# A change to a kernel

A Trainium2 kernel in Tile. Each change is traced through the code before it is run; then its result is given, and at the end why.

## The reference

~~~python
import numpy as np
import jax
import jax.numpy as jnp
def _softmax(x, axis=-1):
    return jax.nn.softmax(x, axis=axis)
def _gelu(x):
    return jax.nn.gelu(x, approximate=True)
def _silu(x):
    return jax.nn.silu(x)
def _sigmoid(x):
    return jax.nn.sigmoid(x)
def _layernorm(x, axis=-1, eps=1e-05):
    m = jnp.mean(x, axis=axis, keepdims=True)
    v = jnp.var(x, axis=axis, keepdims=True)
    return (x - m) / jnp.sqrt(v + eps)
def _scatter_add(tgt, idx, src, axis=0):
    return tgt.at[idx].add(src)
def _segment_sum(src, seg, n):
    return jax.ops.segment_sum(src, seg, n)
kernel_name = 'mk_macaron_d1_jaxref_r4_5a853a'
def setup_inputs(seed: int=0):
    np.random.seed(seed)
    _w = jnp.asarray
    def _L0_attn_setup():
        import jax, jax.numpy as jnp
        import numpy as np
        B, S, D, H = (2, 512, 256, 16)
        HD = D // H
        key = jax.random.key(seed)
        ks = jax.random.split(key, 5)
        return {'x': jax.random.normal(ks[0], (B, S, D), dtype=jnp.float32), 'qkv_w': jax.random.normal(ks[1], (3 * D, D), dtype=jnp.float32) * (1.0 / np.sqrt(D)), 'qkv_b': jax.random.normal(ks[2], (3 * D,), dtype=jnp.float32) * 0.02, 'proj_w': jax.random.normal(ks[3], (D, D), dtype=jnp.float32) * (1.0 / np.sqrt(D)), 'proj_b': jax.random.normal(ks[4], (D,), dtype=jnp.float32) * 0.02}
    _L0_attn_in = _L0_attn_setup()
    def _L0_ffn_setup():
        import jax, jax.numpy as jnp
        import numpy as np
        TOP_K = 4
        CAP_FACTOR = 4
        def swiglu(x, w1, w2, w3):
            return jax.nn.silu(x @ w1) * (x @ w3) @ w2
        key = jax.random.key(seed)
        ks = jax.random.split(key, 8)
        B, S, D, H, E = (2, 512, 256, 128, 32)
        Hs = 2 * H
        sd = lambda *sh: 1.0 / np.sqrt(sh[-2])
        x = jax.random.normal(ks[0], (B, S, D), dtype=jnp.float32)
        Wg = jax.random.normal(ks[1], (D, E), dtype=jnp.float32) * (1.0 / np.sqrt(D))
        W1 = jax.random.normal(ks[2], (E, D, H), dtype=jnp.float32) * (1.0 / np.sqrt(D))
        W3 = jax.random.normal(ks[3], (E, D, H), dtype=jnp.float32) * (1.0 / np.sqrt(D))
        W2 = jax.random.normal(ks[4], (E, H, D), dtype=jnp.float32) * (1.0 / np.sqrt(H))
        Ws1 = jax.random.normal(ks[5], (D, Hs), dtype=jnp.float32) * (1.0 / np.sqrt(D))
        Ws3 = jax.random.normal(ks[6], (D, Hs), dtype=jnp.float32) * (1.0 / np.sqrt(D))
        Ws2 = jax.random.normal(ks[7], (Hs, D), dtype=jnp.float32) * (1.0 / np.sqrt(Hs))
        return {'x': x, 'Wg': Wg, 'W1': W1, 'W2': W2, 'W3': W3, 'Ws1': Ws1, 'Ws2': Ws2, 'Ws3': Ws3}
    _L0_ffn_in = _L0_ffn_setup()
    _d = {'L0_attn_x': _L0_attn_in['x'], 'L0_attn_qkv_w': _L0_attn_in['qkv_w'], 'L0_attn_qkv_b': _L0_attn_in['qkv_b'], 'L0_attn_proj_w': _L0_attn_in['proj_w'], 'L0_attn_proj_b': _L0_attn_in['proj_b'], 'L0_ffn_Wg': _L0_ffn_in['Wg'], 'L0_ffn_W1': _L0_ffn_in['W1'], 'L0_ffn_W2': _L0_ffn_in['W2'], 'L0_ffn_W3': _L0_ffn_in['W3'], 'L0_ffn_Ws1': _L0_ffn_in['Ws1'], 'L0_ffn_Ws2': _L0_ffn_in['Ws2'], 'L0_ffn_Ws3': _L0_ffn_in['Ws3']}
    _x0 = _d['L0_attn_x']
    _d['L0_attn_x'] = jax.random.normal(jax.random.fold_in(jax.random.key(seed), 1), (1, 4096, 256), dtype=_x0.dtype)
    del _x0
    return _d
def reference(L0_attn_x, L0_attn_qkv_w, L0_attn_qkv_b, L0_attn_proj_w, L0_attn_proj_b, L0_ffn_Wg, L0_ffn_W1, L0_ffn_W2, L0_ffn_W3, L0_ffn_Ws1, L0_ffn_Ws2, L0_ffn_Ws3):
    def _L0_attn_ref(x, qkv_w, qkv_b, proj_w, proj_b):
        import jax, jax.numpy as jnp
        import numpy as np
        B, S, D, H = (2, 512, 256, 16)
        HD = D // H
        b, s, d = x.shape
        qkv = jnp.einsum('bsd,ed->bse', x, qkv_w) + qkv_b
        qkv = qkv.reshape(b, s, 3, H, HD)
        q = jnp.transpose(qkv[:, :, 0], (0, 2, 1, 3))
        k = jnp.transpose(qkv[:, :, 1], (0, 2, 1, 3))
        v = jnp.transpose(qkv[:, :, 2], (0, 2, 1, 3))
        scale = 1.0 / jnp.sqrt(jnp.asarray(HD, dtype=x.dtype))
        scores = jnp.einsum('bhqe,bhke->bhqk', q, k) * scale
        attn = jax.nn.softmax(scores, axis=-1)
        out = jnp.einsum('bhqk,bhke->bhqe', attn, v)
        out = jnp.transpose(out, (0, 2, 1, 3)).reshape(b, s, d)
        out = jnp.einsum('bsd,ed->bse', out, proj_w) + proj_b
        return out
    def _L0_ffn_ref(x, Wg, W1, W2, W3, Ws1, Ws2, Ws3):
        import jax, jax.numpy as jnp
        import numpy as np
        TOP_K = 4
        CAP_FACTOR = 4
        def swiglu(x, w1, w2, w3):
            return jax.nn.silu(x @ w1) * (x @ w3) @ w2
        B, S, D = x.shape
        E = Wg.shape[1]
        T = B * S
        xf = x.reshape(T, D)
        scores = jax.nn.softmax(xf @ Wg, axis=-1)
        weights, indices = jax.lax.top_k(scores, TOP_K)
        P = T * TOP_K
        pair_expert = indices.reshape(-1)
        pair_token = jnp.repeat(jnp.arange(T), TOP_K)
        pair_weight = weights.reshape(-1).astype(xf.dtype)
        C = CAP_FACTOR * P // E
        y = jnp.zeros_like(xf)
        for e in range(E):
            pos = jnp.nonzero(pair_expert == e, size=C, fill_value=P)[0]
            valid = pos < P
            safe = jnp.minimum(pos, P - 1)
            tok = jnp.where(valid, pair_token[safe], 0)
            w = jnp.where(valid, pair_weight[safe], 0.0)
            xg = xf[tok]
            out = swiglu(xg, W1[e], W2[e], W3[e]) * w[:, None]
            y = y.at[tok].add(out)
        z = swiglu(xf, Ws1, Ws2, Ws3)
        return (y + z).reshape(B, S, D)
    x = L0_attn_x
    x = x + 0.5 * _L0_ffn_ref(_layernorm(x, axis=-1), L0_ffn_Wg, L0_ffn_W1, L0_ffn_W2, L0_ffn_W3, L0_ffn_Ws1, L0_ffn_Ws2, L0_ffn_Ws3)
    x = x + _L0_attn_ref(_layernorm(x, axis=-1), L0_attn_qkv_w, L0_attn_qkv_b, L0_attn_proj_w, L0_attn_proj_b)
    x = x + 0.5 * _L0_ffn_ref(_layernorm(x, axis=-1), L0_ffn_Wg, L0_ffn_W1, L0_ffn_W2, L0_ffn_W3, L0_ffn_Ws1, L0_ffn_Ws2, L0_ffn_Ws3)
    return x
_drawn_inputs = setup_inputs
def setup_inputs(seed=0):
    import zlib
    import numpy as np
    out = dict(_drawn_inputs(seed))
    spreads = {}
    factors = {'L0_attn_proj_b': 3.162}
    for name, (base, spread) in spreads.items():
        noise = np.random.default_rng([zlib.crc32(name.encode()), seed]).standard_normal(out[name].shape)
        drawn = base * np.exp(spread * noise) if base else spread * noise
        out[name] = jnp.asarray(drawn.astype(out[name].dtype))
    for name, factor in factors.items():
        out[name] = (out[name] * factor).astype(out[name].dtype)
    return out
~~~

## The kernel

This version passes the check below. Parts that the changes do not touch are left out, as marked.

~~~python
from contextlib import ExitStack
import concourse.bass as bass
import concourse.tile as tile
from concourse import mybir
from concourse._compat import with_exitstack
from concourse.bass_isa import ReduceOp
from concourse.masks import make_identity, make_upper_triangular
F32 = mybir.dt.float32
I32 = mybir.dt.int32
U32 = mybir.dt.uint32
AF = mybir.ActivationFunctionType
ALU = mybir.AluOpType
AX = mybir.AxisListType
PSUM = bass.MemoryType.PSUM
DRAM = bass.MemoryType.DRAM
P = 128
T = 4096
D = 256
NT = T // P
NC = D // P
EPS = 1e-5
NH = 16
HD = 16
HP = 32
NG = NH * HP // P
HG = NH // NG
HV = HD + 1
QB = 512
QT = QB // P
NQB = T // QB
SCALE = 0.25
SAFE = 60.0
E = 32
K = 4
H = 128
HS = 256
CAP = 4 * T * K // E
S0 = 512
LOW = 256
BO = 128
NOV = 24
NOVMAX = 112
NSLOT = E * S0 + NOVMAX * BO
CLEARED = E * S0 + NOV * BO
PIECES = 24
RW = D + 2 * K
KR = K + 1
BIG = float(1 << 20)
ORDERED = {getattr(mybir.EngineType, n) for n in ("PE", "Activation", "DVE", "SP")}
# ... lines 50 to 64 left out
):
    nc = tc.nc
    const = ctx.enter_context(tc.tile_pool(name="const", bufs=1))
    dram = ctx.enter_context(tc.tile_pool(name="dram", bufs=1, space=DRAM))
    x_in = x.rearrange("b (t p) d -> p (b t) d", p=P)
    x_out = out.rearrange("b (t p) d -> p (b t) d", p=P)
    xgs = [dram.tile([NSLOT + P, RW], F32, name=f"xg{i}") for i in range(2)]
    ys = dram.tile([NSLOT + T * KR, D], F32, name="ys")
    by_token = ys[NSLOT:, :].rearrange("(t p k) d -> p t k d", p=P, k=KR)
    x1 = dram.tile([T, D], F32, name="x1")
    x1_at = x1[:].rearrange("(t p) d -> p t d", p=P)
    qd = dram.tile([NQB, NG, P, QB], F32, name="qd")
    ident = const.tile([P, P], F32, name="ident")
    make_identity(nc, ident[:])
    before = const.tile([P, P], F32, name="before")
    make_upper_triangular(nc, before[:], val=1.0, diag=False)
    ones = const.tile([P, P], F32, name="ones")
    nc.gpsimd.memset(ones[:], 1.0)
    def iota(name, shape, pattern, base, step):
        t = const.tile(shape, F32, name=name)
        nc.gpsimd.iota(
            t[:], pattern, base=base, channel_multiplier=step, allow_small_or_imprecise_dtypes=True
        )
        return t
# ... lines 89 to 93 left out
    first = const.tile([P, E], F32, name="first")
    nc.vector.tensor_scalar(first[:], iota_e[:], float(S0), None, ALU.mult)
    zeros = const.tile([P, RW], F32, name="zeros")
    nc.vector.memset(zeros[:], 0.0)
    wg_sb = const.tile([P, NC, E], F32, name="wg_sb")
    nc.scalar.dma_start(wg_sb[:], wg.rearrange("(c p) e -> p c e", p=P))
    ws13_sb = const.tile([P, NC, 2 * HS], F32, name="ws13_sb")
    nc.scalar.dma_start(ws13_sb[:], ws13.rearrange("(c p) h -> p c h", p=P))
    ws2_sb = const.tile([P, HS // P, D], F32, name="ws2_sb")
    nc.scalar.dma_start(ws2_sb[:], ws2.rearrange("(c p) d -> p c d", p=P))
    wproj_sb = const.tile([P, NG // 2, D], F32, name="wproj_sb")
# ... lines 105 to 111 left out
    bqk_sb = const.tile([P, 2 * NG], F32, name="bqk_sb")
    nc.scalar.dma_start(bqk_sb[:], bqk)
    def normalize(pool, xt, xn, n, on_act=False):
        mv = pool.tile([P, n, 2], F32, tag="mv", name="mv")
        for i in range(n):
            st = pool.tile([P, 6], F32, tag="st", name="st")
            nc.vector.bn_stats(st[:], xt[:, i, :])
            nc.vector.bn_aggr(mv[:, i, :], st[:])
        ve = pool.tile([P, n], F32, tag="ve", name="ve")
        nc.vector.tensor_scalar(ve[:], mv[:, :, 1], EPS, None, ALU.add)
        r = pool.tile([P, n], F32, tag="r", name="r")
        r2 = pool.tile([P, n], F32, tag="r2", name="r2")
# ... lines 124 to 129 left out
        for _ in range(3):
# ... lines 131 to 145 left out
    def turned(pm, xn, n, xT, copy):
        for c in range(NC):
            for i0 in range(0, n, QT):
                tp = pm.tile([P, QB], F32, tag="m", name="tp")
                for i in range(QT):
                    nc.tensor.transpose(
                        tp[:, i * P : (i + 1) * P], xn[i0 + i][:, c * P : (c + 1) * P], ident[:]
                    )
                copy(xT[:, c, i0 * P : (i0 + QT) * P], tp[:])
                yield
    class Layer:
        def __init__(self, index, keep, n, copy):
            self.index, self.n, self.copy = index, n, copy
            self.xg = xgs[index]
            self.nch = NT // n
            self.wk = keep.tile([P, NT, K], F32, name=f"wk{index}")
            self.sidx = keep.tile([P, NT, K], I32, name=f"sidx{index}")
            for name, m in (("count", E), ("held", E), ("total", 1), ("shift", E)):
                t = keep.tile([P, m], F32, name=f"{name}{index}")
                nc.vector.memset(t[:], 0.0)
                setattr(self, name, t)
            self.given = keep.tile([P, 3, self.nch, E], F32, name=f"given{index}")
        def route(self, ch, xt, pool, pm):
# ... lines 169 to 172 left out
            def tile(shape, name, dtype=F32, bufs=1):
                return pool.tile(shape, dtype, tag=name, name=name, bufs=bufs)
            def over_e(a):
                return a.unsqueeze(2).to_broadcast(shape)
            def over_t(a):
                return a.unsqueeze(1).to_broadcast(shape)
            xr = tile([P, n, RW], "xr", bufs=3 if self.index == 0 else 2)
            xT = tile([P, NC, n * P], "xT", bufs=self.nch if self.index == 0 else 1)
# ... lines 181 to 185 left out
            lg = pm.tile([P, n, E], F32, tag="m", name="lg")
# ... lines 187 to 226 left out
            pos_ps = pm.tile([P, 2, n, E], F32, tag="m", name="pos_ps")
# ... lines 228 to 268 left out
            over = tile(shape, "over")
# ... lines 270 to 308 left out
        def shared(self, ch, xt, xT, pool, pm):
            nh = HS // P
            for i0 in range(0, self.n, QT):
                hT = pool.tile([P, nh, QB], F32, tag="shT", name="shT")
                for hc in range(nh):
                    u = pool.tile([P, QB], F32, tag="u", name="u")
                    for j in range(2):
                        ps = pm.tile([P, QB], F32, tag="m", name="sh_ps")
                        h0 = j * HS + hc * P
                        for c in range(NC):
                            nc.tensor.matmul(
                                ps[:],
                                ws13_sb[:, c, h0 : h0 + P],
                                xT[:, c, i0 * P : (i0 + QT) * P],
                                start=(c == 0),
                                stop=(c == NC - 1),
                            )
                        if j == 0:
                            th = pool.tile([P, QB], F32, tag="th", name="th")
                            nc.scalar.activation(th[:], ps[:], AF.Tanh, scale=0.5)
                            nc.vector.scalar_tensor_tensor(
                                u[:], th[:], 1.0, ps[:], ALU.add, ALU.mult
                            )
                        else:
                            nc.vector.tensor_mul(hT[:, hc, :], u[:], ps[:])
                        yield
                for i in range(0, QT, 2):
                    o = pm.tile([P, 2, D], F32, tag="m", name="so")
                    for j in range(2):
                        for hc in range(nh):
                            nc.tensor.matmul(
                                o[:, j, :],
                                hT[:, hc, (i + j) * P : (i + j + 1) * P],
                                ws2_sb[:, hc, :],
                                start=(hc == 0),
                                stop=(hc == nh - 1),
                            )
                    t = i0 + i
                    nc.vector.scalar_tensor_tensor(
                        xt[:, t : t + 2, :], o[:], 0.25, xt[:, t : t + 2, :], ALU.mult, ALU.add
                    )
                    yield
            t0 = ch * self.n
            nc.sync.dma_start(by_token[:, t0 : t0 + self.n, K, :], xt[:])
        def shared_half(self, xt, xT, t0, pool, pm):
            nh = HS // P
            made = []
            for hc in range(nh):
                pair = []
                for j in range(2):
                    ps = pm.tile([P, QB], F32, tag="m", name="sh_ps")
                    h0 = j * HS + hc * P
                    for c in range(NC):
                        nc.tensor.matmul(
                            ps[:],
                            ws13_sb[:, c, h0 : h0 + P],
                            xT[:, c, :],
                            start=(c == 0),
                            stop=(c == NC - 1),
                        )
                    pair.append(ps)
                th = pool.tile([P, QB], F32, tag="th", name="th", bufs=4)
                nc.scalar.activation(th[:], pair[0][:], AF.Tanh, scale=0.5)
                made.append((th, *pair))
            yield
            hT = pool.tile([P, nh, QB], F32, tag="shT", name="shT", bufs=3)
            for hc, (th, h1, h3) in enumerate(made):
                u = pool.tile([P, QB], F32, tag="u", name="u")
                nc.vector.scalar_tensor_tensor(u[:], th[:], 1.0, h1[:], ALU.add, ALU.mult)
                nc.vector.tensor_mul(hT[:, hc, :], u[:], h3[:])
            yield
            for i in range(0, QT, 2):
                o = pm.tile([P, 2, D], F32, tag="m", name="so")
                for j in range(2):
                    for hc in range(nh):
                        nc.tensor.matmul(
                            o[:, j, :],
                            hT[:, hc, (i + j) * P : (i + j + 1) * P],
                            ws2_sb[:, hc, :],
                            start=(hc == 0),
                            stop=(hc == nh - 1),
                        )
                part = xt[:, i : i + 2, :]
                nc.vector.scalar_tensor_tensor(part, o[:], 0.25, part, ALU.mult, ALU.add)
            nc.sync.dma_start(by_token[:, t0 : t0 + QT, K, :], xt)
            yield
        def low(self, pool):
            least = pool.tile([P, 1], F32, name="least", bufs=1)
            nc.vector.tensor_reduce(least[:], self.count[:], AX.X, ALU.min)
            flag = pool.tile([P, 1], I32, name="low", bufs=1)
            nc.vector.tensor_scalar(flag[:], least[:], float(LOW), None, ALU.is_lt)
            return flag
        def clear_low(self, pool):
            n = LOW // P
            shape = [P, E, n]
            at = pool.tile(shape, F32, name="at", bufs=1)
# ... lines 405 to 411 left out
            row = pool.tile(shape, F32, name="low_row", bufs=1)
# ... lines 413 to 423 left out
            away = pool.tile([P, 1], F32, name="low_away", bufs=1)
            nc.vector.tensor_scalar(away[:], iota_p[:], float(NSLOT), None, ALU.add)
            rowi = pool.tile([P, E * n], I32, name="low_rowi", bufs=1)
# ... lines 427 to 436 left out
        def experts(self, low=None):
            if low is not None:
                few = nc.values_load(low[0:1, 0:1], min_val=0, max_val=1)
                with tc.If(few > 0), tc.tile_pool(name="low", bufs=1) as pool:
                    self.clear_low(pool)
            with (
                tc.tile_pool(name=f"expert{self.index}", bufs=3, reuse_waits="tile") as pool,
                tc.tile_pool(name=f"ps_t{self.index}", bufs=2, space=PSUM) as ps_t,
                tc.tile_pool(name=f"ps_h{self.index}", bufs=4, space=PSUM) as ps_h,
                tc.tile_pool(name=f"ps_o{self.index}", bufs=2, space=PSUM) as ps_o,
# ... lines 447 to 460 left out
        def share_out(self, pool, pm, scratch):
            def tile(n, name, dtype=F32, pool=pool):
                name = f"{name}_{self.index}"
                return pool.tile([P, n], dtype, tag=name, name=name, bufs=1)
            self.wrow = tile(NOVMAX, "wrow", I32)
            self.eb = tile(NOVMAX, "eb")
            self.more = tile(1, "more", I32)
            nc.vector.tensor_scalar(self.more[:], self.total[:], float(NOV), None, ALU.is_gt)
            whole = tile(1, "whole", I32, scratch)
            nc.vector.tensor_copy(whole[:], iota_p[:])
            nc.vector.tensor_scalar(
                whole[:], whole[:], E.bit_length() - 1, None, ALU.arith_shift_right
            )
            mod = tile(1, "mod", F32, scratch)
            nc.vector.tensor_copy(mod[:], whole[:])
            nc.vector.tensor_scalar(mod[:], mod[:], -float(E), iota_p[:], ALU.mult, ALU.add)
            expert_of = tile(P, "expert_of", F32, scratch)
            nc.vector.tensor_scalar(expert_of[:], ones[:], mod[:], None, ALU.mult)
            halves = []
            nch = P // E
            for h in range(self.nch // nch):
                columns = tile(3, f"columns{h}")
                for i in range(3):
                    tp = pm.tile([P, P], F32, tag="m", name="given_ps")
                    part = self.given[:, i, h * nch : (h + 1) * nch, :]
                    nc.tensor.transpose(tp[:], part.rearrange("p c e -> p (c e)"), ident[:])
                    nc.vector.tensor_copy(columns[:, i : i + 1], tp[:, 0:1])
                end = tile(1, f"end{h}")
                nc.vector.tensor_add(end[:], columns[:, 0:1], columns[:, 1:2])
                member = tile(NOVMAX, f"member{h}")
                inside = tile(NOVMAX, "inside", F32, scratch)
                nc.vector.tensor_scalar(member[:], iota_b[:], columns[:, 0:1], None, ALU.is_ge)
                nc.vector.tensor_scalar(inside[:], iota_b[:], end[:], None, ALU.is_lt)
                nc.vector.tensor_mul(member[:], member[:], inside[:])
                halves.append((member, columns))
            ps = pm.tile([P, NOVMAX], F32, tag="m", name="eb_ps")
            for h, (member, _) in enumerate(halves):
                nc.tensor.matmul(
                    ps[:],
                    expert_of[:],
                    member[:],
                    start=(h == 0),
                    stop=(h == len(halves) - 1),
                )
            nc.vector.tensor_copy(self.eb[:], ps[:])
            nc.vector.tensor_scalar(
                self.wrow[:], self.eb[:], float(P), iota_p[:], ALU.mult, ALU.add
            )
            self.halves = halves
        def clear_rest(self, pool, ps_t, halves):
            nch = P // E
            taken = pool.tile([P, nch, E], F32, tag="taken", name="taken", bufs=1)
# ... lines 513 to 519 left out
            tp = ps_t.tile([P, P], F32, tag="tp", name="taken_ps")
            nc.tensor.transpose(tp[:], taken[:].rearrange("p c e -> p (c e)"), ident[:])
            ps = ps_t.tile([P, NOVMAX], F32, tag="tp", name="limit_ps")
            for h, (member, columns) in enumerate(halves):
                limit = pool.tile([P, 1], F32, tag="limit", name="limit", bufs=1)
# ... lines 525 to 532 left out
            full = pool.tile([P, NOVMAX], F32, tag="full", name="full", bufs=1)
            nc.vector.tensor_scalar(full[:], iota_b[:], float(BO), iota_p[:], ALU.mult, ALU.add)
            row = pool.tile([P, NOVMAX], F32, tag="row", name="row", bufs=1)
# ... lines 536 to 539 left out
            away = pool.tile([P, 1], F32, tag="away", name="away", bufs=1)
            nc.vector.tensor_scalar(away[:], iota_p[:], float(NSLOT), None, ALU.add)
            rowi = pool.tile([P, NOVMAX], I32, tag="rowi", name="rowi", bufs=1)
# ... lines 543 to 552 left out
            def weights(i):
                if i < len(blocks):
                    made.append(self.load_weights(*blocks[i], pool))
            def rows(i):
                if i < len(blocks):
                    made[i].update(self.load_rows(*blocks[i], pool))
# ... lines 559 to 572 left out
        def load_weights(self, kind, i, pool):
            tag = "w" if kind == "expert" else "wb"
            w = pool.tile([P, 2 * NC * H + D], F32, tag=tag, name=tag, bufs=4)
# ... lines 576 to 585 left out
        def load_rows(self, kind, i, pool):
# ... lines 587 to 591 left out
            xb = pool.tile([P, n, RW], F32, tag=tag, name=tag)
# ... lines 593 to 598 left out
        def turn(self, b, pool, ps_t):
            n, xb = b["n"], b["xb"]
            xT = pool.tile([P, NC, S0], F32, tag="xT", name="xT", bufs=2)
            for c in range(NC):
                tp = ps_t.tile([P, S0], F32, tag="tp", name="xbt_ps")
# ... lines 604 to 611 left out
            pair = pool.tile([P, S0 // P, K], F32, tag="pair", name="pair")
# ... lines 613 to 615 left out
            to = pool.tile([P, S0 // P], F32, tag="to", name="to")
            nc.vector.tensor_reduce(to[:, :n], pair[:, :n], AX.X, ALU.add)
            toi = pool.tile([P, S0 // P], I32, tag="toi", name="toi", bufs=12)
# ... lines 619 to 623 left out
        def first_half(self, b, pool, ps_h):
            w, xT, n = b["w"], b["xT"], b["n"]
            h = []
            for j in range(2):
                ps = ps_h.tile([P, S0], F32, tag="h", name="h")
# ... lines 629 to 637 left out
            s1 = pool.tile([P, S0], F32, tag="s1", name="s1", bufs=2)
            nc.scalar.activation(s1[:, : n * P], h[0][:, : n * P], AF.Silu)
            hT = pool.tile([P, S0], F32, tag="hT", name="hT", bufs=2)
            nc.vector.tensor_mul(hT[:, : n * P], s1[:, : n * P], h[1][:, : n * P])
            b["hT"] = hT
        def second_half(self, b, pool, ps_o):
            w2, hT, n = b["w"][:, 2 * NC * H :], b["hT"], b["n"]
            yb = pool.tile([P, S0 // P, D], F32, tag="yb", name="yb", bufs=6)
            group = f"send{self.index}"
            for i0 in range(0, n, 2):
                m = min(2, n - i0)
                o = ps_o.tile([P, 2, D], F32, tag="o", name="o")
# ... lines 650 to 666 left out
        def finished(self, pool, t, xt):
            y = pool.tile([P, KR, D], F32, tag="y", name="y")
            nc.sync.dma_start(y[:], by_token[:, t, :, :])
            self.add_up(y, t, xt)
        def add_up(self, y, t, xt):
            for k in range(K):
                nc.vector.scalar_tensor_tensor(
                    xt,
                    y[:, k, :],
                    self.wk[:, t, k : k + 1],
                    y[:, K, :] if k == 0 else xt,
                    ALU.mult,
                    ALU.add,
                )
    def first_front(layer, keep):
        n = layer.n
        with (
            tc.tile_pool(name="front", bufs=2) as pool,
            tc.tile_pool(name="ps_f", bufs=8, space=PSUM) as pm,
            tc.manual_schedule(engines=ORDERED),
        ):
            rows = 8
            zero = pool.tile([P, rows * RW], F32, name="zero", bufs=1)
            nc.vector.memset(zero[:], 0.0)
            nch = layer.nch
            xts = [
                pool.tile([P, n, D], F32, tag="x", name="xt", bufs=nch) for _ in range(nch)
            ]
            def load(ch, m):
                for i in range(0, n, m):
                    t = ch * n + i
                    nc.sync.dma_start(xts[ch][:, i : i + m, :], x_in[:, t : t + m, :])
# ... lines 699 to 713 left out
            xTs = []
            def go_on(ch, pieces):
                for _ in range(pieces):
                    next(routes[ch])
            turns = NC * n // QT
            def norm(ch):
                go_on(ch, 2)
                xTs.append(layer.xT)
            def halves():
                for h in range(NT // QT):
                    ch, i = divmod(h, n // QT)
                    yield layer.shared_half(
                        xts[ch][:, i * QT : (i + 1) * QT, :],
                        xTs[ch][:, :, i * QB : (i + 1) * QB],
                        h * QT,
                        pool,
                        pm,
                    )
            half = halves()
            late = []
            def finish():
                while late:
                    next(late.pop(0))
# ... lines 737 to 765 left out
    def projections(layer, side):
        keep, kT, v = side
        norm = keep.tile([P, 2, NQB], F32, name="norm")
        sums = keep.tile([P, NC, NQB], F32, name="sums")
        with (
            tc.tile_pool(name="proj", bufs=2, reuse_waits="tile") as pool,
            tc.tile_pool(name="ps_p", bufs=8, space=PSUM) as pm,
            tc.manual_schedule(engines=ORDERED),
        ):
            wqk_sb = pool.tile([P, NC, 2 * NG * P], F32, name="wqk_sb", bufs=1)
# ... lines 776 to 778 left out
            wv_sb = pool.tile([P, NC, NH, HD], F32, name="wv_sb", bufs=1)
# ... lines 780 to 786 left out
            bv_sb = pool.tile([P, NH, HP], F32, name="bv_sb", bufs=1)
# ... lines 788 to 790 left out
            bproj_sb = pool.tile([P, D], F32, name="bproj_sb", bufs=1)
            nc.scalar.dma_start(bproj_sb[:], bproj.to_broadcast([P, D]))
            nc.vector.memset(v[:, :, :, HD : HD + 1], 1.0)
            def fetch(t):
                y = pool.tile([P, KR, D], F32, tag="y", name="y", bufs=6)
                nc.sync.dma_start(y[:], by_token[:, t, :, :])
                return y
            ys_of = {}
            def begin(c):
                xt = pool.tile([P, QT, D], F32, tag="x", name="xt")
# ... lines 801 to 804 left out
                xn = pool.tile([P, QT, D], F32, tag="xn", name="xn")
# ... lines 806 to 813 left out
            def queries_or_keys(c, i, xT):
                squares = []
                for g in range(NG):
                    ps = pm.tile([P, QB], F32, tag="m", name="qk_ps")
# ... lines 818 to 826 left out
                    if i == 0:
                        q = pool.tile([P, QB], F32, tag="q", name="q", bufs=3)
# ... lines 829 to 834 left out
                    sq = pool.tile([P, QB], F32, tag="sq", name="sq", bufs=2 * NG - 2)
# ... lines 836 to 838 left out
            def norms(c, i, squares):
                ps = pm.tile([P, QB], F32, tag="m", name="sq_ps")
                for g in range(NG):
                    nc.tensor.matmul(
                        ps[g * HP : (g + 1) * HP, :],
                        of_head2,
                        squares[g][:],
                        start=True,
                        stop=True,
                    )
                nc.vector.tensor_reduce(norm[:, i, c : c + 1], ps[:], AX.X, ALU.max)
            def values(c, xT):
                for t in range(0, QT, 2):
                    ps = pm.tile([P, 2, D], F32, tag="m", name="v_ps")
# ... lines 853 to 871 left out
            for c in range(NQB):
                xT = pool.tile([P, NC, QB], F32, tag="xT", name="xT")
# ... lines 874 to 884 left out
            most = small.tile([P, 3], F32, name="most")
            nc.vector.tensor_reduce(most[:, 0:2], norm[:], AX.X, ALU.max)
            mean_in = small.tile([P, NC], F32, name="mean_in")
            nc.vector.tensor_reduce(mean_in[:], sums[:], AX.X, ALU.add)
            nc.vector.tensor_scalar(mean_in[:], mean_in[:], 1.0 / T, None, ALU.mult)
            ps = pm.tile([P, NG], F32, tag="m", name="kmean_ps")
# ... lines 891 to 899 left out
            mean = small.tile([P, NG], F32, name="mean")
            nc.vector.tensor_add(mean[:], ps[:], bqk_sb[:, NG:])
            nc.vector.tensor_mul(mean[:], mean[:], mean[:])
            ps = pm.tile([P, 1], F32, tag="m", name="mean_ps")
# ... lines 904 to 912 left out
            bound = small.tile([P, 2], F32, name="bound")
# ... lines 914 to 917 left out
            top = small.tile([P, 2], F32, name="top")
            nc.gpsimd.partition_all_reduce(top[:], bound[:], P, ReduceOp.max)
            shift = small.tile([P, 1], F32, name="shift")
            nc.vector.tensor_scalar(shift[:], top[:, 0:1], -1.0, SAFE, ALU.mult, ALU.add)
            nc.vector.tensor_scalar(shift[:], shift[:], 0.0, -4 * SAFE, ALU.min, ALU.max)
            low = small.tile([P, 1], F32, name="low")
            nc.vector.tensor_sub(low[:], shift[:], top[:, 1:2])
            within = small.tile([P, 1], F32, name="within")
            nc.vector.tensor_scalar(within[:], low[:], -SAFE, None, ALU.is_ge)
            flag = small.tile([P, 1], I32, name="flag")
# ... lines 928 to 931 left out
    def take_maxima(kT):
        with (
            tc.tile_pool(name="maxima", bufs=2, reuse_waits="tile") as pool,
            tc.tile_pool(name="ps_x", bufs=3, space=PSUM) as ps_x,
        ):
            for b in range(NQB):
                for g in range(NG):
                    q = pool.tile([P, QB], F32, tag="q", name="q")
                    nc.sync.dma_start(q[:], qd[b, g])
                    for t in range(QT):
                        neg = pool.tile([P, P], F32, tag="neg", name="neg")
                        nc.gpsimd.memset(neg[:], 0.0)
                        for j in range(HG):
                            rows = slice(j * HP, (j + 1) * HP)
                            part = pool.tile([P, NQB // 2], F32, tag="part", name="part")
                            for i in range(NQB // 2):
                                ps = ps_x.tile([P, 2, QB], F32, tag="s", name="max_ps")
                                for a in range(2):
                                    k0 = (2 * i + a) * QB
                                    nc.tensor.matmul(
                                        ps[:, a, :],
                                        q[rows, t * P : (t + 1) * P],
                                        kT[rows, g, k0 : k0 + QB],
                                        start=True,
                                        stop=True,
                                    )
                                nc.vector.tensor_reduce(
# ... lines 959 to 961 left out
                            nc.vector.tensor_reduce(
                                neg[:, col : col + 1], part[:], AX.X, ALU.max, negate=True
                            )
                        tp = ps_x.tile([P, P], F32, tag="m", name="neg_ps", bufs=1)
                        nc.tensor.transpose(tp[:], neg[:], ident[:])
                        cols = slice(t * P, (t + 1) * P)
                        nc.vector.tensor_add(q[:, cols], q[:, cols], tp[:])
                    nc.sync.dma_start(qd[b, g], q[:])
    class Banks:
        RING = 6
        def __init__(self, pool):
            self.all = pool.tile([P, self.RING + 2, QB], F32, name="banks")
            self.next = 0
            self.turn = 0
            self.lent = 0
        def acc(self):
            return self.all[:, self.RING + self.turn, :]
        def other(self):
            return self.RING + 1 - self.turn
        def tile(self, shape, dtype, tag, name):
            self.lent = 1
            bank = self.all[:, self.other(), :]
            n = 1
            for m in shape[1:]:
                n *= m
            names = "abcd"[: len(shape) - 1]
            sizes = dict(zip(names, shape[1:]))
            return bank[:, :n].rearrange(f"p ({' '.join(names)}) -> p {' '.join(names)}", **sizes)
        def scores(self):
            n = HG
            banks, runs = [], []
            if not self.lent:
                banks.append(self.other())
                runs.append([0])
                n -= 1
            self.lent = max(0, self.lent - 1)
            ring = [(self.next + i) % self.RING for i in range(n)]
            self.next = (self.next + n) % self.RING
            for i, k in enumerate(ring):
                banks.append(k)
                if i >= 2 and len(runs[-1]) == 1 and k == ring[i - 1] + 1:
                    runs[-1].append(len(banks) - 1)
                else:
                    runs.append([len(banks) - 1])
            return banks, runs
    def attention(layer, kT, v, shift, keep):
        steps = [(b, g, t) for b in range(NQB) for g in range(NG) for t in range(NT)]
        later = {}
        qs, xs, outs = {}, {}, {}
        with (
            tc.tile_pool(name="attend", bufs=2, reuse_waits="tile") as pool,
            tc.tile_pool(name="ps_a", bufs=1, space=PSUM) as ps_a,
            tc.manual_schedule(engines=ORDERED),
        ):
            pm = Banks(ps_a)
            nc.vector.memset(pm.all[:, Banks.RING :, :], 0.0)
            def load_queries(b, g):
                q = pool.tile([P, QB], F32, tag="q", name="q", bufs=3)
                nc.sync.dma_start(q[:], qd[b, g])
                qs[b, g] = q
            def shift_queries(b, g):
                q = qs[b, g]
                nc.vector.tensor_scalar(q[:], q[:], shift[:], None, ALU.add)
            def load_x(b):
                xs[b] = pool.tile([P, QT, D], F32, tag="x", name="xq")
                nc.sync.dma_start(xs[b][:], x1_at[:, b * QT : (b + 1) * QT, :])
            def scores(b, g, t):
# ... lines 1029 to 1039 left out
                ex = pool.tile([P, HG, QB], F32, tag="ex", name="ex", bufs=3)
# ... lines 1041 to 1045 left out
                return ex
            def values(n, b, g, t, ex):
                acc = pm.acc()
                for j in range(HG):
# ... lines 1050 to 1062 left out
            def divide(n, b, g, acc):
                o = pool.tile([P, QB], F32, tag="o", name="o")
                nc.vector.tensor_copy(o[:], acc)
                den = pool.tile([P, QB], F32, tag="den", name="den", bufs=1)
                nc.vector.stream_shuffle(den[:], o[:], [HD] * HP)
                nc.vector.reciprocal(den[:], den[:])
                if g % 2 == 0:
                    both = pool.tile([P, QB], F32, tag="both", name="both", bufs=3)
                    outs[b, g // 2] = both
                    nc.vector.scalar_tensor_tensor(
                        both[:], o[:], low_half[:], den[:], ALU.mult, ALU.mult
                    )
                else:
                    both = outs[b, g // 2]
                    nc.vector.scalar_tensor_tensor(
                        o[:], o[:], low_half[:], den[:], ALU.mult, ALU.mult
                    )
                    nc.vector.stream_shuffle(den[:], o[:], [(i + HD) % HP for i in range(HP)])
                    nc.vector.tensor_add(both[:], both[:], den[:])
                if g == NG - 1:
                    for i in range(0, QT, 2):
                        at(n + 5 + i, lambda i=i: project_out(b, i))
                    free = [
                        m
                        for m in range(n + 9, n + 1 + NG * NT)
                        if 3 <= (m - n - 1) % NT <= 24 and (m - n - 1) % 3 == 0
                    ]
                    for m, f in zip(free, front(b)):
                        at(m, f)
            def at(n, f):
                later.setdefault(n, []).append(f)
            def front(b):
                made = {}
                def piece():
                    if "it" not in made:
                        made["it"] = both()
                    next(made["it"], None)
                def both():
                    xt = xs[b]
                    yield from layer.route(b, xt, pool, pm)
                    if b == NQB - 1:
                        layer.share_out(keep, pm, pool)
                    yield from layer.shared(b, xt, layer.xT, pool, pm)
                return [piece] * PIECES
            def project_out(b, i):
                pr = pm.tile([P, 2, D], F32, tag="m", name="pr_ps")
                for a in range(2):
                    for h in range(NG // 2):
                        nc.tensor.matmul(
                            pr[:, a, :],
                            outs[b, h][:, (i + a) * P : (i + a + 1) * P],
                            wproj_sb[:, h, :],
                            start=(h == 0),
                            stop=(h == NG // 2 - 1),
                        )
                part = xs[b][:, i : i + 2, :]
                nc.vector.tensor_add(part, part, pr[:])
            load_queries(0, 0)
            shift_queries(0, 0)
            load_x(0)
            for i in range(CLEARED // P):
                at(
                    i + 1,
                    lambda i=i: nc.sync.dma_start(
                        xgs[1][i * P : (i + 1) * P, :], zeros[:]
                    ),
                )
            at(0, lambda: nc.vector.memset(zeros[:], 0.0))
            for n, (b, g, t) in enumerate(steps):
                if t == 0 and n + NT < len(steps):
                    nb, ng, _ = steps[n + NT]
                    at(n + 2, lambda nb=nb, ng=ng: load_queries(nb, ng))
# ... lines 1135 to 1139 left out
            for n, step in enumerate(steps):
                if n + ahead < len(steps):
                    parts[n + ahead] = scores(*steps[n + ahead])
                values(n, *step, parts.pop(n))
# ... lines 1144 to 1146 left out
    of_head = const.tile([P, HG, HP // HG], F32, name="of_head")
    nc.gpsimd.memset(of_head[:], 1.0)
    for base, step, sign in ((0, -HP, 1), (HD - 1, HP, -1)):
        nc.gpsimd.affine_select(
            of_head[:],
            of_head[:],
            pattern=[[step, HG], [0, HP // HG]],
            compare_op=ALU.is_ge,
            fill=0.0,
# ... lines 1156 to 1159 left out
    rows = const.tile([P, HG], F32, name="rows")
    nc.gpsimd.memset(rows[:], 1.0 / SCALE)
    nc.gpsimd.affine_select(
        rows[:],
        rows[:],
        pattern=[[-HP, HG]],
        compare_op=ALU.is_equal,
        fill=0.0,
# ... lines 1168 to 1170 left out
    behind = const.tile([P, 1], F32, name="behind")
    nc.vector.tensor_reduce(behind[:], rows[:], AX.X, ALU.add)
    low_half = const.tile([P, 1], F32, name="low_half")
    nc.vector.tensor_reduce(low_half[:], of_head[:, :, 0], AX.X, ALU.add)
    with tc.tile_pool(name="keep0", bufs=1) as keep:
        layer = Layer(0, keep, 2 * QT, nc.scalar.copy)
        low = first_front(layer, keep)
        layer.experts(low)
        side = ctx.enter_context(tc.tile_pool(name="side", bufs=1, side="right"))
        with tc.tile_pool(name="kv", bufs=1, side="right", reuse_waits="tile") as kv:
            kT = kv.tile([P, NG, T], F32, name="kT")
            v = kv.tile([P, NT, NH, HV], F32, name="v")
# ... lines 1183 to 1189 left out
    with (
        tc.tile_pool(name="last", bufs=6, reuse_waits="tile") as pool,
        tc.manual_schedule(engines=ORDERED),
    ):
        ready = []
        for t in range(NT):
            xt = pool.tile([P, D], F32, tag="x", name="xt")
# ... lines 1197 to 1202 left out
_OUTS = [((1, T, D), "float32")]
# ... lines 1204 to 1211 left out
    def by_partition(a):
        return a.reshape(E, NC, P, H).transpose(0, 2, 1, 3).reshape(E, P, NC * H)
# ... lines 1214 to 1227 left out
def kernel(**inputs):
# ... lines 1229 to 1236 left out
    for name, a in laid_out.items():
        a = _np.ascontiguousarray(a)
        arrays[f"in_{name}_dram"] = a
        args.append(
            nc.dram_tensor(
# ... lines 1242 to 1244 left out
    for i, (shape, dtype) in enumerate(_OUTS):
        dt = _mybir.dt.from_np(_np.dtype(dtype))
        args.append(nc.dram_tensor(f"out_{i}_dram", shape, dt, kind="ExternalOutput").ap())
# ... lines 1248 to 1253 left out
~~~

## The check

Each version is built for the chip and then run in the instruction-level simulator with its race detector on. The run must end, and the outputs must be finite and agree with the reference within bounds. A version can fail by a data race, a semaphore race, a deadlock, NaN or inf, wrong values, a read of memory that it has not written, or a refusal by the build. The simulator fills memory that was never written with NaN and refuses most reads of bytes that still belong to an earlier tile. Tile gives a tile its slot at its first write; tiles of one tag take their slots in the order in which the code first writes them, while other ready work may be reordered; a deadlock over slots is found when the kernel is built. The race detector takes semaphore waits and drains, with what follows from them, as order. Queue order serves between TensorE's matmuls and transposes, except in the row-tile case below; on another engine it does not order a compute instruction's write after an earlier compute instruction's read, whatever the distance. It also counts as data races, when nothing orders them, two engines on one PSUM bank and 32-partition quadrant, reads included; two matmuls from different row tiles of one tiling mode into one bank and quadrant; and two Pool instructions in which different Q7 cores both read or both write the same 16 partitions, the cores being counted from each operand's start partition. A wait on an engine's compute instruction covers its earlier compute instructions. Most reads of SBUF or PSUM bytes last written under another tensor's name are refused, padding included.

## Change 1, to the kernel above

~~~diff
--- before.py
+++ after.py
@@ -42,6 +42,7 @@
 NOVMAX = 112
 NSLOT = E * S0 + NOVMAX * BO
 CLEARED = E * S0 + NOV * BO
+LATER = (3, 4, 5, 6)
 PIECES = 24
 RW = D + 2 * K
 KR = K + 1
@@ -73,6 +74,7 @@
     by_token = ys[NSLOT:, :].rearrange("(t p k) d -> p t k d", p=P, k=KR)
     x1 = dram.tile([T, D], F32, name="x1")
     x1_at = x1[:].rearrange("(t p) d -> p t d", p=P)
+    xTd = dram.tile([len(LATER), P, NC * QB], F32, name="xTd")
     qd = dram.tile([NQB, NG, P, QB], F32, name="qd")
     ident = const.tile([P, P], F32, name="ident")
     make_identity(nc, ident[:])
@@ -350,7 +352,7 @@
                     yield
             t0 = ch * self.n
             nc.sync.dma_start(by_token[:, t0 : t0 + self.n, K, :], xt[:])
-        def shared_half(self, xt, xT, t0, pool, pm):
+        def shared_half(self, xt, xT, t0, pool, pm, bufs=3):
             nh = HS // P
             made = []
             for hc in range(nh):
@@ -367,11 +369,11 @@
                             stop=(c == NC - 1),
                         )
                     pair.append(ps)
-                th = pool.tile([P, QB], F32, tag="th", name="th", bufs=4)
+                th = pool.tile([P, QB], F32, tag="th", name="th", bufs=2 * bufs - 2)
                 nc.scalar.activation(th[:], pair[0][:], AF.Tanh, scale=0.5)
                 made.append((th, *pair))
             yield
-            hT = pool.tile([P, nh, QB], F32, tag="shT", name="shT", bufs=3)
+            hT = pool.tile([P, nh, QB], F32, tag="shT", name="shT", bufs=bufs)
             for hc, (th, h1, h3) in enumerate(made):
                 u = pool.tile([P, QB], F32, tag="u", name="u")
                 nc.vector.scalar_tensor_tensor(u[:], th[:], 1.0, h1[:], ALU.add, ALU.mult)
@@ -973,6 +975,7 @@
             self.all = pool.tile([P, self.RING + 2, QB], F32, name="banks")
             self.next = 0
             self.turn = 0
+            self.over = False
             self.lent = 0
         def acc(self):
             return self.all[:, self.RING + self.turn, :]
@@ -980,7 +983,9 @@
             return self.RING + 1 - self.turn
         def tile(self, shape, dtype, tag, name):
             self.lent = 1
-            bank = self.all[:, self.other(), :]
+            if self.over:
+                self.next = (self.next + 1) % (self.RING + 2)
+            bank = self.all[:, self.next if self.over else self.other(), :]
             n = 1
             for m in shape[1:]:
                 n *= m
@@ -1079,7 +1084,7 @@
                     )
                     nc.vector.stream_shuffle(den[:], o[:], [(i + HD) % HP for i in range(HP)])
                     nc.vector.tensor_add(both[:], both[:], den[:])
-                if g == NG - 1:
+                if g == NG - 1 and b < NQB - 1:
                     for i in range(0, QT, 2):
                         at(n + 5 + i, lambda i=i: project_out(b, i))
                     free = [
@@ -1100,9 +1105,13 @@
                 def both():
                     xt = xs[b]
                     yield from layer.route(b, xt, pool, pm)
-                    if b == NQB - 1:
-                        layer.share_out(keep, pm, pool)
-                    yield from layer.shared(b, xt, layer.xT, pool, pm)
+                    if b not in LATER:
+                        yield from layer.shared(b, xt, layer.xT, pool, pm)
+                    elif b < NQB - 2:
+                        nc.sync.dma_start(x1_at[:, b * QT : (b + 1) * QT, :], xt[:])
+                        nc.sync.dma_start(
+                            xTd[b - LATER[0]], layer.xT[:].rearrange("p c q -> p (c q)")
+                        )
                 return [piece] * PIECES
             def project_out(b, i):
                 pr = pm.tile([P, 2, D], F32, tag="m", name="pr_ps")
@@ -1144,6 +1153,49 @@
             for n in sorted(later):
                 for f in later[n]:
                     f()
+            pm.over = True
+            last = NQB - 1
+            layer.copy = nc.scalar.copy
+            halves = {}
+            def half(b, xt, xT):
+                halves[b] = layer.shared_half(xt, xT, b * QT, pool, pm, bufs=2)
+            half(last - 1, xs[last - 1][:], layer.xT)
+            for b in LATER[:-1]:
+                both = pool.tile([P, HG, QB], F32, tag="ex", name="ex", bufs=3)
+                n = NC * QB
+                flat = both[:].rearrange("p j q -> p (j q)")
+                nc.sync.dma_start(flat[:, :n], xTd[b - LATER[0]])
+                x_of = flat[:, n:].rearrange("p (t d) -> p t d", t=QT)
+                nc.sync.dma_start(x_of, x1_at[:, b * QT : (b + 1) * QT, :])
+                half(b, x_of, flat[:, :n].rearrange("p (c q) -> p c q", c=NC))
+            def go_on(b, pieces=1):
+                for _ in range(pieces):
+                    next(halves[b])
+            go_on(last - 1, 2)
+            for i in range(0, QT, 2):
+                project_out(last, i)
+            route = layer.route(last, xs[last], pool, pm)
+            next(route)
+            next(route)
+            go_on(last - 1)
+            go_on(LATER[0])
+            for _ in range(NC + 1):
+                next(route)
+            go_on(LATER[0])
+            go_on(LATER[1])
+            for _ in range(3):
+                next(route)
+            go_on(LATER[0])
+            for _ in range(2):
+                next(route)
+            layer.share_out(keep, pm, pool)
+            half(last, xs[last][:], layer.xT)
+            rest = [*LATER[1:-1], last]
+            go_on(rest[0])
+            for b, after in zip(rest, rest[1:]):
+                go_on(after, 2)
+                go_on(b)
+            go_on(rest[-1])
     of_head = const.tile([P, HG, HP // HG], F32, name="of_head")
     nc.gpsimd.memset(of_head[:], 1.0)
     for base, step, sign in ((0, -HP, 1), (HD - 1, HP, -1)):
~~~

### Trace

**Step 1. The diff, hunk by hunk.**
- `LATER = (3, 4, 5, 6)` is a new constant.
- `xTd` is a new DRAM tile [4, 128, 1024].
- `shared_half` gains `bufs=3`. It sizes tag `th` as `2 * bufs - 2` and tag `shT` as `bufs`.
- `Banks` gains `over`. When it is set, `tile()` advances `next` modulo 8 and returns that bank of `banks`.
- `divide` no longer schedules `project_out` and `front` for block 7.
- `both()` runs `shared` only outside `LATER`. For blocks 3, 4 and 5 it stores `xt` to `x1_at` and `layer.xT` to `xTd`. `share_out` leaves it.
- The tail after the `later` loop runs the halves of blocks 6, 3, 4, 5 and 7, the last `project_out`, the route of block 7 and `share_out`. It touches tags `ex`, `th`, `u`, `shT`, and all 8 PSUM banks.

**Step 2. Does `bufs` alter the first layer?** With the default 3, `th` gets 4 and `shT` gets 3, as before. In the tail `bufs=2` gives 2 and 2, equal to the `attend` pool's default used by `shared`. No tag changes size.

**Step 3. Who writes `xTd` and the reloaded x?** For b = 3, 4, 5 the index `b - LATER[0]` is 0, 1, 2. The SP DMA writes [128, 1024] from `layer.xT`, and the tail reads the same index under the same name. Index 3 is never read. `x1_at` for these blocks is rewritten from `xt` after `route`, and `load_x(b)` for them has already been consumed. Tile orders the DRAM write before the read through its access history.

**Step 4. Do the `ex` tiles fit and free up?** NG = 16·32/128 = 4 and HG = 4, so `ex` is [128, 4, 512], 2048 floats. xT takes 1024 and x takes QT·D = 1024, exactly full. Three tiles are taken with `bufs=3`. All score tiles were popped by `values` earlier in program order, so the slots come free. The views are [P, 4, 256] and [P, 2, 512], the shapes that `shared_half` indexes.

**Step 5. Is `layer.xT` of block 6 overwritten too soon?** Tag `xT` has one buffer for index 1. `half(last - 1, ..., layer.xT)` binds block 6's tile, and `go_on(last - 1, 2)` issues its matmuls before `route = layer.route(last, ...)` runs. Order holds. `xs[6]` and `xs[7]` occupy the two `x` buffers and no load follows them.

**Step 6. Do the halves' generators run out?** `shared_half` has three yields. Block 6 gets 2 + 1. Block 3 gets 1 + 1 + 1. Block 4 gets 1, then as `rest[0]` 1, then 1. Block 5 gets 2 + 1, and block 7 gets 2 + 1. Every count is 3, so none raises. Route gets 2 + 3 + 3 + 2 = 10 pieces; its body is left out, so that count cannot be confirmed.

**Step 7. Are the SBUF tags `th` and `shT` live too often?** The issue order is 6a 6b, project, route×2, 6c, 3a, route×3, 3b, 4a, route×3, 3c, route×2, `share_out`, 4b, 5a, 5b, 4c, 7a, 7b, 5c, 7c. `th` lives from a to b. Only one half is between those at any time, using two tiles. `shT` lives from b to c, at most two (4 and 5, then 5 and 7). No slot cycle arises.

**Step 8. How long do PSUM banks have to live?** Stage a makes four `sh_ps` banks: h1 and h3 for hc = 0 and 1. Stage a reads only h1, for the tanh. Stage b reads both again: `nc.vector.scalar_tensor_tensor(u[:], th[:], 1.0, h1[:], ...)` and `nc.vector.tensor_mul(hT[:, hc, :], u[:], h3[:])`. So from a to b all four banks must survive. The over-mode ring has 8 banks and no liveness: `self.next = (self.next + 1) % (self.RING + 2)`. At most four further `pm.tile` calls may fall between a and b.
- Block 6: 0 calls between a and b.
- Block 3: `NC + 1` = 3 route pieces lie between. Two look like `turned`, each with one `tp`, and one more may be `lg`. That is about 3 calls, though the body is unseen.
- Blocks 5 and 7: 0 calls.

**Step 9. Block 4, by hand.** Let 4a take banks 0, 1, 2, 3 (relative numbering). Then:
- Three route pieces issue r ≥ 0 tiles (perhaps `pos_ps`). Take r = 0, the kindest case.
- 3c issues two `so` tiles: banks 4 and 5.
- Two more route pieces; again count 0.
- `share_out(keep, pm, pool)`: nch = P // E = 4. The attention layer is routed once per block of QT tiles, so `self.nch` is 32/4 = 8 and there are two halves of three `given_ps`. These take banks 6, 7, 0, then 1, 2, 3. `eb_ps` takes bank 4.
- 4b then reads banks 0 to 3.

All four now hold transposes of `given` in columns 0:128 in place of the projections of block 4. Even with `self.nch` = 4 there would be 2 + 3 + 1 = 6 calls, beyond the four allowed. Any extra route tile only wipes more.

**Step 10. Does anything stop or order this?** `Banks.tile` returns a view of the single tile `self.all`. The slot machinery therefore sees no new tile and no stale-tile refusal. Tile's access history orders the transposes after the tanh read and the DVE reads after the transposes, so no race follows. The Trainium skill's PSUM page says a matmul flagged as first overwrites its output and clears only bits elsewhere in the bank; the transposes here should do the same. So columns 128:512 keep the projections and columns 0:128 are replaced.

**Step 11. What reaches the output?** For hc = 0 and 1, `u` becomes (tanh + 1) times routing counts, and it is multiplied by other routing counts. `given` holds block numbers and block counts, which are finite and not activations. `hT[:, :, 0:128]` of block 4 is wrong, so 3c-like stage 4c adds a wrong shared-expert term to the 128 tokens of tile t = 16. `by_token[:, 16, K, :]` carries it to the final sum. Reading `given` is legitimate, and nothing is divided, so no NaN arises here.

**Step 12. Remaining places.** `project_out(last, i)` runs after all `later` work, hence after `divide` filled `outs[7, 1]`. Its banks come after 6b has consumed its own. `layer.copy = nc.scalar.copy` reads PSUM on ScalarE, which is legal. `share_out` follows ten route pieces and reads `given` and `total`. The piece count is unseen and is the only other risk.

**Step 13. Weighing.** The bank wrap in block 4 is fixed by program order and so is met on every schedule. It replaces live projections by routing numbers while every access stays ordered. The forecast is a run that ends with finite outputs that disagree with the reference for the tokens of one tile.

Verdict before the run: it gives wrong values (chance of passing: 4 in 100).

### Result

The version gave wrong values.

~~~text
output 0 (1, 4096, 256): relative error 1.098e-01 (under 2e-2 is asked for); farthest at (0, 2056, 202): -0.5520369410514832 for 2.4945361614227295
~~~

## Trying a fix

Step 9 found this fault: row 2056 is 16·128 + 8, in tile t = 16, the first of block 4, as step 11 forecast; hence 1.098e-01. A repair must read block 4's four banks before `share_out` reuses them; running 4b directly after 4a leaves the bank sequence unchanged.

~~~diff
--- before.py
+++ after.py
@@ -1183,5 +1183,5 @@
                 next(route)
             go_on(LATER[0])
-            go_on(LATER[1])
+            go_on(LATER[1], 2)
             for _ in range(3):
                 next(route)
@@ -1192,5 +1192,4 @@
             half(last, xs[last][:], layer.xT)
             rest = [*LATER[1:-1], last]
-            go_on(rest[0])
             for b, after in zip(rest, rest[1:]):
                 go_on(after, 2)
~~~

4b takes no bank, so nothing falls between block 4's projections and their reads. Its pieces still total 2 + 1. `shT` holds blocks 3 and 4, then 4 and 5 once 3c is done, so two slots suffice. Block 3 remains open across three route pieces, likely three banks and at most four allowed. That unseen count, whose damage the farthest element could have hidden, is the main remaining risk, and a modest one. Chance of passing: 90 in 100.

The patched version passed the check.

The pass bears out that the piece counts and `shT` slots hold; the patched version was not run on a chip. The patch cures the fault: 4b now precedes the last five route pieces and `share_out`. "A repair must read block 4's four banks before `share_out` reuses them" is too strong: starting 4a after it would also do. Block 3's "likely three banks" stays a guess, of which the pass bears out only the limit of four, and `Banks.tile` still ignores liveness.

## Why change 1 failed

The deciding rule comes from the code: a ring of eight banks handed out in turn keeps a stage's four banks only while at most four further requests come before they are read. Before the change, `shared_half` drew its banks from the pool `ps_f`, where Tile frees a slot only after the last use of its tile. In attention, `shared` read each `sh_ps` bank before its next `yield`. A chip would compute the same wrong values, since the overwrite follows program order (not run).

The trace in hindsight. The forecast was right. Step 9 decided it, on the limit of four calls set in step 8. The failing run bears out the overrun of block 4's banks, though it does not give the exact number of calls. The patched version keeps the order of bank requests and moves only the stage that reads block 4's banks, so its pass supports that cause, and also the ten route pieces of step 6. Step 8 guessed which route pieces take banks, and step 11 guessed what `given` holds; the route body is left out. Step 12 called the piece count the only other risk, although block 3's count of bank requests was unseen too. The figure of eight chunks rests on blocks of QT tiles, since the second `Layer` call is left out, yet four chunks already overrun.

To carry over. When a change interleaves generators over a hand-made rotating PSUM ring, count every bank request between a stage that fills banks and the later stage that reads them, including requests made inside helper calls placed between the two.
